# A change to a kernel

A Trainium2 kernel in raw Bass. Each change is traced through the code before it is run; then its result is given, and at the end why.

## The inputs

From the reference program:

~~~python
kernel_name = 'mk_xattn_ffn_d2_seqx_r4_99bfd0'
~~~

The reference program's inputs, by name, type and shape:

~~~text
x: float32 [8, 256, 256]
ctx_1024: float32 [8, 256, 256]
L0_xattn_in_proj_w: float32 [768, 256]
L0_xattn_in_proj_b: float32 [768]
L0_xattn_out_w: float32 [256, 256]
L0_xattn_out_b: float32 [256]
L0_ffn_router_w: float32 [16, 256]
L0_ffn_gate_up_w: float32 [16, 256, 512]
L0_ffn_down_w: float32 [16, 256, 256]
L0_ffn_shared_gate_w: float32 [512, 256]
L0_ffn_shared_up_w: float32 [512, 256]
L0_ffn_shared_down_w: float32 [256, 512]
L1_xattn_Wq: float32 [256, 256]
L1_xattn_bq: float32 [256]
L1_xattn_Wk: float32 [256, 256]
L1_xattn_bk: float32 [256]
L1_xattn_Wv: float32 [256, 256]
L1_xattn_bv: float32 [256]
L1_xattn_Wo: float32 [256, 256]
L1_xattn_bo: float32 [256]
L1_ffn_W_router: float32 [256, 8]
L1_ffn_b_router: float32 [8]
L1_ffn_W1: float32 [8, 256, 1024]
L1_ffn_b1: float32 [8, 1024]
L1_ffn_W2: float32 [8, 1024, 256]
L1_ffn_b2: float32 [8, 256]
~~~

## The kernel

This version passes the check below. Parts that the changes do not touch are left out, as marked.

~~~python
from contextlib import ExitStack
import concourse.bass as bass
from concourse import mybir
def xattn_moe_program(nc, a, out):
    F32, BF16, F16 = mybir.dt.float32, mybir.dt.bfloat16, mybir.dt.float16
    U32, I32 = mybir.dt.uint32, mybir.dt.int32
    ALU, ACT, AX = mybir.AluOpType, mybir.ActivationFunctionType, mybir.AxisListType
    ds = bass.ds
    P = 128
    N, D = a["x"].shape
    T = N // P
    KD = D // P
    TC = 4
    CW = TC * P
    NC = T // TC
# ... lines 16 to 27 left out
    NE = [16, 8]
    NS = [48, 39]
    QUAD = 4
    SPREAD = [[0, 1, 3, 4, 4], [0, 2, 3, 4, 5, 7, 8]]
    GROUPS = NC
# ... lines 33 to 36 left out
    WCOL = [KD * UPW[l] + HK[l] * D for l in range(2)]
    PIECES = 16
    PER = [PIECES // e for e in NE]
    PCOL = [WCOL[l] // PER[l] for l in range(2)]
    AHEAD = 5
# ... lines 42 to 47 left out
    with ctx:
        def sb(name, shape, dt=F32):
            return ctx.enter_context(nc.sbuf_tensor(name, shape, dt))
        def sem(name):
# ... lines 52 to 59 stand in the diff
        iota_e = consts[:, 3 * P:3 * P + 16]
        iota_c = consts[:, 3 * P + 16:3 * P + 32]
        iota_s = consts[:, 3 * P + 32:3 * P + 32 + 48]
        arena = sb("arena", [P, 38656])
        k_stack, q_stack = (arena[:, w:w + 8192].bitcast(F16).rearrange("p (h t) -> p h t", h=H // 2) for w in (0, 8192))
        k_parts, q_parts = ([arena[:, w + 1024 * u:w + 1024 * (u + 1)].bitcast(F16).rearrange("p (s m t) -> p s m t", s=PARTS, m=KD)
                             for u in range(2)] for w in (16384, 18432))
# ... lines 67 to 75 stand in the diff
        v_all = arena3[:, 0:T * H * V1].rearrange("p (t h c) -> p t h c", t=T, h=H)
        xnT_all = arena3[:, 0:KD * N].rearrange("p (k t) -> p k t", k=KD)
        ctxT = [arena4[:, 1024 * u:1024 * (u + 1)].rearrange("p (k t) -> p k t", k=KD) for u in range(2)]
        rows = [arena4[:, 256 * u:256 * (u + 1)] for u in range(2)]
        rowsT = [[arena4[:, 512 + 128 * (2 * u + part):640 + 128 * (2 * u + part)].bitcast(F16).rearrange("p (k t) -> p k t", k=KD)
                  for part in range(2)] for u in range(2)]
        hid = arena4[:, 1536:2560]
        gate_act = [arena4[:, 2048 + 256 * u:2304 + 256 * u] for u in range(2)]
        hidT = [[arena4[:, 2560 + 512 * (2 * u + part):3072 + 512 * (2 * u + part)].bitcast(F16).rearrange("p (k t) -> p k t", k=8)
                 for part in range(2)] for u in range(2)]
# ... lines 86 to 92 stand in the diff
        sh_gate, sh_up = (xn_buf[:, 1024 * u:1024 * (u + 1)].rearrange("p (k n) -> p k n", k=KD) for u in range(2))
        sh_down = xnT_buf[:, 0:1024].rearrange("p (k n) -> p k n", k=SHB)
# ... lines 95 to 101 stand in the diff
        wv, wo = att_w[:, 2], att_w[:, 3]
        wqk = arena4[:, 2048:3072].rearrange("p (w k d) -> p w k d", w=2, k=KD)
        wq, wk = wqk[:, 0], wqk[:, 1]
        bqk_raw, bqk = sb("bqk_raw", [P, 2, KD]), sb("bqk", [P, 2, KD])
        far = arena4[0:16, 3072:3584].bitcast(F16)
        bvo = sb("bvo", [P, 2, D])
        router_w = sb("router_w", [P, KD, 16])
        router_b = sb("router_b", [P, 16])
        stats = sb("stats", [P, TC, 6])
        mean_var = sb("mean_var", [P, TC, 2])
# ... lines 112 to 118 stand in the diff
        logits = sb("logits", [P, T, 16])
        top = sb("top", [P, T, 8])
        top_i = sb("top_i", [P, T, 8], U32)
        idx_f = sb("idx_f", [P, 2, T, 1])
        hot1, hot2, hot, cnt, run0, run1 = (arena4[:, 2560 + 256 * i:2560 + 256 * (i + 1)] for i in range(6))
        over = arena4[:, 4096:4352].rearrange("p (e c) -> p e c", c=16)
        tiles_e, end0, end1, base = (sb(n, [P, 16]) for n in ("tiles_e", "end0", "end1", "base"))
        slot_f = sb("slot_f", [P, 2, T])
        slot = sb("slot", [P, 2, T], I32)
        le = arena4[:, 4352:5120].rearrange("p (s e) -> p s e", e=16)
        exp_f = sb("exp_f", [P, 48])
        expert = sb("expert", [P, 48], I32)
        packed_f = sb("packed_f", [P, 48])
# ... lines 132 to 137 stand in the diff
        mx = [bank[:, 0], bank[:, 1]]
        sc = [bank[:, 2:4], bank[:, 4:6]]
# ... lines 140 to 151 stand in the diff
                kparts_ready qparts_ready v_ready chunk_step
# ... lines 153 to 165 stand in the diff
            s["gathered"] = [sem(f"gathered{g}_{l}") for g in range(2)]
            return s
        B = [block_sems(l) for l in range(2)]
        sh = {n: sem(f"sh_{n}") for n in ("w_in", "xT_kept", "gu_mm", "act", "hid", "d_mm", "x")}
        class Steps:
            def __init__(self, eng, s, start=0):
                self.eng, self.sem, self.start, self.n = eng, s, start, 0
            def then(self, ins):
                self.n += 1
                ins.then_inc(self.sem, 1)
                self.eng.wait_ge(self.sem, self.start + self.n)
        def after(eng, s, count):
            if not (isinstance(count, int) and count <= 0):
                eng.wait_ge(s, count)
# ... lines 180 to 188 left out
        def in_all_pairs(eng, n, step):
            step(0, 0)
            step(1, 1)
            with eng.Fori(1, n // 2 - 1) as j:
                for u in range(2):
                    step(j * 2 + u, u)
            for i in range(n // 2 * 2 - 2, n):
                step(i, i % 2)
# ... lines 197 to 215 left out
        def load_attention_weights(queue, l):
            s = B[l]
            w = a[f"att_w{l}"].rearrange("(q p) n -> p q n", p=P)
            queue.dma_start(att_w[:, 0:2].rearrange("p w k n -> p (w k) n"), w[:, 0:2 * KD]).then_inc(once["w_in"], 16)
            for g in range(2):
                queue.dma_start(bqk_raw[64 * g:64 * g + 64].rearrange("p b m -> p (b m)"),
                                a[f"bqk{l}"][64 * g:64 * g + 64].rearrange("(s r) c -> r s c", s=4)).then_inc(once["w_in"], 16)
            queue.dma_start(att_w[:, 2:4].rearrange("p w k n -> p (w k) n"), w[:, 2 * KD:4 * KD]).then_inc(once["w_in"], 16)
            for i in range(2):
                queue.dma_start(bvo[:, i], a[f"bvo{l}"][i:i + 1, :].to_broadcast([P, D])).then_inc(once["w_in"], 16)
# ... lines 226 to 231 stand in the diff
            def project(l):
                s = B[l]
                def load_context(c, u):
                    after(sp, s["v_mm"], c - 1)
                    sp.dma_start(ctxT[u], a["ctxT"].rearrange("(k p) t -> p k t", p=P)[:, :, ds(c * CW, CW)]).then_inc(s["ctx_in"][u], 16)
# ... lines 237 to 247 left out
                sp.wait_ge(once["far_set"], l + 1)
                for g in range(2):
                    sp.dma_start(k_stack[64 * g + KR:64 * g + KR + 1].rearrange("o h t -> o (h t)"), far).then_inc(once["far_in"], 16)
# ... lines 251 to 260 left out
            def route(l):
                s = B[l]
# ... lines 263 to 272 stand in the diff
                        if c == NC - 1:
                            sp.wait_ge(s["tr_mm"], 2 * NC)
                            sp.dma_start(sh_gate, a["sh_gate"].rearrange("(k p) n -> p k n", p=P)).then_inc(sh["w_in"], 16)
                            sp.wait_ge(s["r_mm"], c)
                            sp.dma_start(sh_down, a["sh_down"].rearrange("(k p) n -> p k n", p=P)).then_inc(sh["w_in"], 16)
                        sp.wait_ge(sh["xT_kept"], c * 16 + 16)
                    sp.wait_ge(s["xn_kept"], c * 16 + 16)
                    if l == 0 and c == NC - 1:
                        sp.dma_start(sh_up, a["sh_up"].rearrange("(k p) n -> p k n", p=P)).then_inc(sh["w_in"], 16)
                in_chunks(step)
            def load_weights0():
                s, up, dn, first = B[0], a["exp_up0"], a["exp_dn0"], KD * UPW[0]
# ... lines 285 to 291 stand in the diff
                                 up[q].rearrange("(k p) n -> p k n", p=P)).then_inc(s["w_staged"][q % 3], 16)
                    sp.dma_start(staged[0][q][:, first:WCOL[0]].rearrange("p (k n) -> p k n", k=HK[0]),
                                 dn[q].rearrange("(k p) n -> p k n", p=P)).then_inc(s["w_staged"][q % 3], 16)
            def load_weights1(lo, hi):
                s = B[1]
                for q in range(lo, hi):
# ... lines 298 to 300 left out
                    if q > AHEAD or stager[q] >= 0:
                        sp.wait_ge(s["w_lo"], max(stager[q], q - AHEAD - 1) + 1)
# ... lines 303 to 327 stand in the diff
            load_x(0)
# ... lines 329 to 336 stand in the diff
                if l == 0:
                    load_weights0()
# ... lines 339 to 350 stand in the diff
            def project(l):
                s = B[l]
                pe.wait_ge(once["wqk_ready"], (l + 1) * 2)
                if l:
                    pe.wait_ge(B[0]["y_ready"], NS[0])
# ... lines 356 to 381 left out
            def attend(l):
# ... lines 383 to 403 left out
                def scores(i, p):
                    half, kv = p // KW, p % KW
                    if p == 0:
                        if i == 0:
                            pe.wait_ge(once["far_in"], (l + 1) * 2 * 16)
# ... lines 409 to 415 left out
                def values(i, u, half):
# ... lines 417 to 427 left out
                def turn_back(i):
                    pe.wait_ge(s["raw_ready"], i + 1)
# ... lines 430 to 498 left out
            def dispatch(l):
                s, E = B[l], NE[l]
# ... lines 501 to 506 stand in the diff
                    pe.wait_ge(sh["w_in"], 3 * 16)
                    pe.wait_ge(sh["xT_kept"], NC * 16)
# ... lines 509 to 525 left out
            def experts(l):
                s, S = B[l], NS[l]
                UB, KW = UPW[l] // P, HK[l]
                if l == 0:
                    pe.wait_ge(sh["hid"], NC * SHB)
                    pe.wait_ge(sh["x"], NC)
# ... lines 532 to 538 stand in the diff
                    each = 4 * WCOL[l]
                    return [pe.snap((digits // NE[l] ** k) % NE[l] * each, min_val=0, max_val=(NE[l] - 1) * each) for k in range(n)]
# ... lines 541 to 568 left out
                def may_turn(i, u):
                    pe.wait_ge(s["rows_in"][u], (i // 2 + 1) * 16)
# ... lines 571 to 592 left out
                def second_product(e, u, n):
                    k, (w, x) = n // len(PASSES), PASSES[n % len(PASSES)]
                    last = mm(yP[u], hidT[u][x][:, k], weights(e, 1, w, k * D, D), start=n == 0, stop=n == n_second - 1)
                    if n == n_second - 1:
                        last.then_inc(s["dn_mm"], 1)
# ... lines 598 to 632 left out
                for i in range(S // QUAD * QUAD - QUAD, S):
                    step(i, i % QUAD)
                e_last = experts_of(S - 1, 1)[0]
                may_finish(S - 1)
# ... lines 637 to 642 stand in the diff
                route(l)
                if l == 0:
                    shared(0, 0)
                dispatch(l)
# ... lines 647 to 652 stand in the diff
            fn = nc.scalar.activation
            def project(l):
                s = B[l]
                def root(c):
                    act.wait_ge(s["var_ready"], c + 1)
                    fn(std[:], var_eps[:], ACT.Sqrt).then_inc(s["sd_ready"], 1)
                def step(c, u):
# ... lines 660 to 666 left out
                    fn(xnT[u], trT, ACT.Copy).then_inc(s["xT_ready"], 1)
# ... lines 668 to 674 left out
                act.wait_ge(once["w_in"], (l + 1) * W_IN)
                if l:
                    act.wait_ge(B[0]["y_ready"], NS[0])
                fn(wqk.rearrange("p w k (a r s) -> p (w k a) r s", r=HD, s=4),
                   att_w[:, 0:2].rearrange("p w k (a s r) -> p (w k a) r s", s=4, r=HD), ACT.Copy, scale=AS).then_inc(once["wqk_ready"], 1)
                fn(bqk[:].rearrange("p b m -> p (b m)"), bqk_raw[:].rearrange("p b m -> p (b m)"), ACT.Copy, scale=AS).then_inc(once["wqk_ready"], 1)
                act.wait_ge(once["wqk_ready"], (l + 1) * 2)
                root(0)
                in_chunks(step)
            def attend(l):
# ... lines 685 to 687 left out
                def step(i, u):
                    first = isinstance(i, int) and i == 0
                    for p in range(NP):
# ... lines 691 to 698 left out
                        fn(dst.rearrange("p (b w) -> p b w", b=2), sc[p % 2], ACT.Exp, scale=SCALE / AS ** 2).then_inc(s["exp_done"], 1)
                        if p == max(NP - 2, 1) and not first:
# ... lines 701 to 707 stand in the diff
                    fn(attT[:].rearrange("p k t -> p (k t)"), misc[:, 0:D], ACT.Copy).then_inc(s["atT_ready"], 1)
                act.wait_ge(s["kparts_ready"], NC)
                act.wait_ge(s["qparts_ready"], NC)
                in_all_pairs(act, T, step)
                copy_attention(T - 1)
            def route(l):
                s = B[l]
                def root(c):
                    act.wait_ge(s["var_ready"], NC + c + 1)
                    fn(std[:], var_eps[:], ACT.Sqrt).then_inc(s["sd_ready"], 1)
                def step(c, u):
# ... lines 719 to 724 left out
                    fn(xnT[u], trT, ACT.Copy).then_inc(s["xT_ready"], 1)
                    if l:
                        cut_all_high1(c, c + 1)
                if l:
                    act.wait_ge(s["x_att"], T)
                root(0)
                in_chunks(step)
            def make_gates(l):
                s = B[l]
                act.wait_ge(s["routed"], 1)
                if l == 0:
                    fn(gates[:], top[:, :, 0:2], ACT.Sigmoid).then_inc(once["gates_ready"], 1)
                else:
                    fn(gap[:], gap[:], ACT.Exp).then_inc(once["gates_ready"], 1)
            def shared(c, u):
                for m in range(SHB):
                    act.wait_ge(sh["gu_mm"], (c * SHB + m) * 2 + 1)
# ... lines 742 to 749 stand in the diff
                if l == 0:
                    act.wait_ge(s["w_staged"][q % 3], (q // 3 + 1) * 32)
                else:
                    act.wait_ge(s["w_staged"][q % (AHEAD + 1)], (q // (AHEAD + 1) + 1) * 16)
                fn(wts[l][:, ds(q * 2, 1)].rearrange("p o c -> p (o c)"), staged[l][q], ACT.Copy, scale=WS).then_inc(s["w_hi"], 1)
# ... lines 755 to 765 stand in the diff
                act.wait_ge(s["xt_mm"], i + 1)
                after(act, s["up_mm"], 2 * (i - 1))
                fn(rowsT[u][0].rearrange("p k t -> p (k t)"), rowsTP[u], ACT.Copy).then_inc(s["rows_hi"], 1)
            def experts0():
                s, S = B[0], NS[0]
# ... lines 771 to 775 left out
                def gate(i, u):
                    act.wait_ge(s["up_mm"], 2 * i + 1)
                    after(act, s["hid_v"], i - 1)
                    fn(gate_act[u], upP[u][:, 0, 0:D], ACT.Silu, scale=1 / WS).then_inc(s["hid_a"], 1)
# ... lines 780 to 783 left out
            def experts1():
                s, S = B[1], NS[1]
# ... lines 786 to 790 left out
                def hidden(i, u):
                    act.wait_ge(s["b1_in"][u], (i // 2 + 1) * 16)
                    for half in range(2):
# ... lines 794 to 798 left out
                        last.then_inc(s["hid_a"], 1)
# ... lines 800 to 804 left out
            for l in range(2):
# ... lines 806 to 809 left out
                if l == 0:
                    act.wait_ge(B[0]["x_att"], T)
                    in_chunks(shared)
                    experts0()
# ... lines 814 to 819 stand in the diff
            own = [Steps(dve, B[l]["step"]) for l in range(2)]
            def normalise(l, c, u, chain, n, free):
                for t in range(TC):
                    last = v.bn_stats(stats[:, t], x_res[:, ds(c * TC + t, 1)].rearrange("p o d -> p (o d)"))
# ... lines 824 to 827 left out
                v.tensor_scalar(var_eps[:], mean_var[:, :, 1], EPS, None, ALU.add).then_inc(B[l]["var_ready"], 1)
# ... lines 829 to 835 left out
            def project(l):
# ... lines 837 to 842 left out
                chain = Steps(dve, s["chunk_step"])
# ... lines 844 to 864 left out
                dve.wait_ge(once["w_in"], (l + 1) * W_IN)
                dve.wait_ge(once["ones_set"], l + 1)
                in_chunks(step)
            def attend(l):
# ... lines 869 to 872 left out
                def maxima(i, u, lo, hi):
                    after(dve, s["nmt_mm"], i - 1)
                    for m in range(lo, hi):
                        dve.wait_ge(s["max_mm"], i * NM + m + 1)
                        v.tensor_reduce(neg_max[u][:, column(m * HM):column(m * HM) + 2 * HM - 1:2], mx[m % 2].rearrange("p (h k) -> p h k", h=HM),
                                        AX.X, ALU.max, negate=True).then_inc(s["max_read"], 1)
                def keep_maxima(i):
                    dve.wait_ge(s["nmt_mm"], i + 1)
                    after(dve, s["shift_in"], i * 2 * 16)
                    v.tensor_scalar(neg_maxT[:], misc[0:H, 0:P], 1 / SHIFT, None, ALU.mult).then_inc(s["nm_ready"], 1)
                def divide(i):
# ... lines 884 to 888 left out
                    v.tensor_tensor(att[:].rearrange("p (h d) -> p h d", h=H), sums[:, :, 0:HD],
                                    inv_den[:].to_broadcast([P, H, HD]), ALU.mult).then_inc(s["norm_done"], 1)
                def add(i):
                    dve.wait_ge(s["op_mm"], i + 1)
                    x = x_res[:, ds(i, 1)].rearrange("p o d -> p (o d)")
                    v.tensor_tensor(x, misc[:, 0:D], x, ALU.add).then_inc(s["x_att"], 1)
# ... lines 895 to 909 left out
                v.memset(attP, 0.0).then_inc(s["v_ready"], 1)
# ... lines 911 to 917 left out
            def route(l):
                s, E = B[l], NE[l]
                chain = Steps(dve, s["chunk_step"], NC * 3)
# ... lines 921 to 925 left out
                def step(c, u):
# ... lines 927 to 931 left out
                    v.tensor_tensor(logits[:, ds(c * TC, TC), 0:E], rP[u][:, 0:TC * E].rearrange("p (t e) -> p t e", t=TC),
                                    router_b[:, 0:E].rearrange("p (o e) -> p o e", o=1).to_broadcast([P, TC, E]),
                                    ALU.add).then_inc(s["lg_ready"], 1)
# ... lines 935 to 941 left out
                dve.wait_ge(s["x_att"], T)
                prepare(0, 0)
                in_chunks(step)
            def dispatch(l):
                s, E, S = B[l], NE[l], NS[l]
                chain = own[l]
# ... lines 948 to 951 left out
                if l == 0:
                    chain.then(v.tensor_copy(idx_f[:, 0], top_i[:, :, 0:1]))
                    v.tensor_copy(idx_f[:, 1], top_i[:, :, 1:2]).then_inc(s["routed"], 1)
                    dve.wait_ge(s["routed"], 1)
                else:
                    chain.then(v.tensor_copy(idx_f[:, 0], top_i[:, :, 0:1]))
                    chain.then(v.tensor_copy(idx_f[:, 1], top_i[:, :, 1:2]))
                    v.tensor_tensor(gap[:], top[:, :, 1], top[:, :, 0], ALU.subtract).then_inc(s["routed"], 1)
                v.tensor_tensor(h1, over_t(iota_e[:, 0:E]), idx_f[:, 0].to_broadcast([P, T, E]), ALU.is_equal)
                chain.then(v.tensor_tensor(h2, over_t(iota_e[:, 0:E]), idx_f[:, 1].to_broadcast([P, T, E]), ALU.is_equal))
# ... lines 962 to 968 stand in the diff
                    v.tensor_copy(dst[:, 0:d], src[:, 0:d])
                    chain.then(v.tensor_tensor(dst[:, d:T], src[:, d:T], src[:, 0:T - d], ALU.add))
# ... lines 971 to 994 left out
                chain.then(v.tensor_tensor(other, other, over_t(base[:, 0:E]), ALU.add))
                chain.then(v.tensor_tensor(other, posP[:, 0:T * E].rearrange("p (t e) -> p t e", t=T), other, ALU.add))
                for i, h in enumerate((h1, h2)):
                    chain.then(v.tensor_tensor(cn, h, other, ALU.mult))
# ... lines 999 to 1009 stand in the diff
                    dve.wait_ge(sh["act"], c * SHB + m + 1)
                    if m == 0:
                        after(dve, sh["d_mm"], c - 1)
                    v.tensor_tensor(sh_hid[u][:, m], suP[m % 2], hid[:, (m % 2) * 512:(m % 2 + 1) * 512], ALU.mult).then_inc(sh["hid"], 1)
# ... lines 1014 to 1016 left out
                v.tensor_tensor(x, sdP, x, ALU.add).then_inc(sh["x"], 1)
            def cut_low(l, q):
# ... lines 1019 to 1021 left out
                v.scalar_tensor_tensor(out=low, in0=staged[l][q], scalar=WS, in1=high, op0=ALU.mult, op1=ALU.subtract).then_inc(s["w_lo"], 1)
            def row_parts(l, i, u):
                s = B[l]
                dve.wait_ge(s["rows_hi"], i + 1)
                v.tensor_tensor(rowsT[u][1].rearrange("p k t -> p (k t)"), rowsTP[u], rowsT[u][0].rearrange("p k t -> p (k t)"),
                                ALU.subtract).then_inc(s["rowsT_ready"], 1)
            def hidden_parts(l, h, dst, count):
# ... lines 1029 to 1031 left out
                v.tensor_tensor(dst[1], h, dst[0], ALU.subtract).then_inc(s["hidT_ready"], 1)
            def keep_result(l, i, u):
                s = B[l]
                dve.wait_ge(s["dn_mm"], i + 1)
                after(dve, s["y_stored"][u], (i // 2) * 16)
                if l == 0:
                    v.tensor_scalar(y_rows[u], yP[u], 1 / (WS * HS[0]), None, ALU.mult).then_inc(s["y_ready"], 1)
# ... lines 1039 to 1045 stand in the diff
                    dve.wait_ge(s["up_mm"], 2 * i + 2)
                    dve.wait_ge(s["hid_a"], i + 1)
                    after(dve, s["hidT_ready"], 2 * i)
                    v.scalar_tensor_tensor(out=hid[:, 0:D], in0=upP[u][:, 1, 0:D], scalar=HS[0] / WS, in1=gate_act[u],
                                           op0=ALU.mult, op1=ALU.mult).then_inc(s["hid_v"], 1)
                    dve.wait_ge(s["hid_v"], i + 1)
                    after(dve, s["dn_mm"], i - 1)
                    hidden_parts(0, hid[:, 0:D], [hidT[u][part][:, 0:KD].rearrange("p k t -> p (k t)") for part in range(2)], i)
                def hidden1(i, u):
                    after(dve, s["dn_mm"], i - 1)
                    for half in range(2):
                        dve.wait_ge(s["hid_a"], 2 * i + half + 1)
                        hidden_parts(1, hid[:, half * 512:(half + 1) * 512],
                                     [hidT[u][part][:, half * 4:half * 4 + 4].rearrange("p k t -> p (k t)") for part in range(2)],
                                     2 * i + half)
                hidden = hidden1 if l else hidden0
                def step(i, u):
                    if not (isinstance(i, int) and i + 2 >= S):
                        row_parts(l, i + 2, u)
                    if not (isinstance(i, int) and i < 1):
                        keep_result(l, i - 1, 1 - u)
                    if not (isinstance(i, int) and i + 1 >= S):
                        hidden(i + 1, 1 - u)
                row_parts(l, 0, 0)
                row_parts(l, 1, 1)
                hidden(0, 0)
                in_all_pairs(dve, S, step)
                keep_result(l, S - 1, (S - 1) % 2)
            def combine(l, g):
# ... lines 1075 to 1081 stand in the diff
                                                      in1=x_res[:, t], op0=ALU.mult, op1=ALU.add)
                        if i == 1:
                            last.then_inc(s["x_ffn"], 1)
                    if i == 0:
# ... lines 1086 to 1091 stand in the diff
                route(l)
                dispatch(l)
# ... lines 1094 to 1113 stand in the diff
                    pool.wait_ge(s["xn_ready"], c + 1)
# ... lines 1115 to 1150 stand in the diff
    from concourse import mybir as mb
    from concourse.bass_utils import run_bass_kernel_spmd as run
# ... lines 1153 to 1187 left out
~~~

## The check

Each version is built for the chip and then run in the instruction-level simulator with its race detector on. The run must end, and the outputs must be finite and agree with the reference within bounds. A version can fail by a data race, a semaphore race, a deadlock, NaN or inf, wrong values, a read of memory that it has not written, or a refusal by the build. The simulator fills memory that was never written with NaN and refuses most reads of bytes that still belong to an earlier tile.

## Change 1, to the kernel above

~~~diff
--- before.py
+++ after.py
@@ -52,8 +52,9 @@
             return ctx.enter_context(nc.semaphore(name))
         def dram(name, shape, dt):
             return nc.dram_tensor(name, shape, dt, kind="Internal").ap()
-        slot_in = dram("slot_in", (NS[0] * P, D), F32)
-        slot_out = [dram(f"slot_out{l}", (NS[l] * P, D), F32) for l in range(2)]
+        xn_d = [dram(f"xn_d{l}", (N, D), F32) for l in range(2)]
+        ranked_d = dram("ranked_d", (3 * N, D), F32)
+        sum_d = dram("sum_d", (N + P, D), F32)
         x_res = sb("x_res", [P, T, D])
         consts = sb("consts", list(a["consts"].shape))
         ident, ltri, ones = consts[:, 0:P], consts[:, P:2 * P], consts[:, 2 * P:3 * P]
@@ -67,9 +68,12 @@
         arena2, arena3, arena4 = arena[:, 24576:28672], arena[:, 28672:33024], arena[:, 33024:38656]
         wts_bytes = arena[:, :].bitcast(mybir.dt.uint8)
         wts = [arena[:, 0:PIECES * PCOL[l]].bitcast(F16).rearrange("p (q c) -> p q c", c=PCOL[l]) for l in range(2)]
-        keep_at = [20480, 28672]
-        xn_all = [arena[:, w:w + T * D].rearrange("p (t d) -> p t d", t=T) for w in keep_at]
-        FREE = [keep_at[l] // PCOL[l] for l in range(2)]
+        INV_AT = [19968, 18432]
+        inv_col = [arena[:, w:w + 2048].bitcast(F16).rearrange("p (i b) -> p i b", b=P) for w in INV_AT]
+        inv_one = [arena[:, w + 2048:w + 2048 + T * S].bitcast(F16).rearrange("p (i s) -> p i s", s=S) for w, S in zip(INV_AT, NS)]
+        inv_two = [arena[:, w + 2048 + T * S:w + 2048 + 3 * T * S].bitcast(F16).rearrange("p (i v s) -> p i v s", v=2, s=S)
+                   for w, S in zip(INV_AT, NS)]
+        INV_PIECE = [INV_AT[l] // PCOL[l] for l in range(2)]
         y_got = arena[:, 20480:20480 + 2 * T * D].rearrange("p (t s d) -> p t s d", t=T, s=2)
         probs = [arena2[:, 1024 * i:1024 * (i + 1)] for i in range(4)]
         sh_hid = [arena2[:, 2048 * u:2048 * (u + 1)].rearrange("p (m t) -> p m t", m=SHB) for u in range(2)]
@@ -86,7 +90,6 @@
         y_rows = [arena4[:, 4608 + 256 * u:4864 + 256 * u] for u in range(2)]
         b2_row = [arena4[:, 5120 + 256 * u:5376 + 256 * u] for u in range(2)]
         b1_col = [arena4[:, 1024 + 8 * u:1032 + 8 * u] for u in range(2)]
-        zeros = arena4[:, 5120:5376]
         xn_buf, xnT_buf = sb("xn_buf", [P, 2048]), sb("xnT_buf", [P, 2048])
         xn = [xn_buf[:, 1024 * u:1024 * (u + 1)].rearrange("p (t d) -> p t d", t=TC) for u in range(2)]
         xnT = [xnT_buf[:, 1024 * u:1024 * (u + 1)].rearrange("p (k t) -> p k t", k=KD) for u in range(2)]
@@ -95,7 +98,7 @@
         place = lambda l, q: arena[:, q * PCOL[l]:(q + 1) * PCOL[l]]
         staged0 = [(arena4[:, 0:1536], place(0, 12) if q < 8 else arena4[:, 2560:4096], place(0, 11) if q < 9 else arena4[:, 4096:5632])[q % 3]
                    for q in range(PIECES)]
-        staged1 = [place(1, FREE[1] - 1 - q % AHEAD) if q < AHEAD + 3 else (xn_buf, xnT_buf, arena4)[(q - AHEAD - 3) % 3][:, 0:PCOL[1]] for q in range(PIECES)]
+        staged1 = [place(1, PIECES - 1 - q % AHEAD) if q < AHEAD + 3 else (xn_buf, xnT_buf, arena4)[(q - AHEAD - 3) % 3][:, 0:PCOL[1]] for q in range(PIECES)]
         staged = [staged0, staged1]
         stager = [q - AHEAD if AHEAD <= q < AHEAD + 3 else q - 3 if q >= AHEAD + 6 else -1 for q in range(PIECES)]
         att_w = sb("att_w", [P, 4, KD, D])
@@ -112,7 +115,7 @@
         var_eps, std, rstd = (sb(n, [P, TC]) for n in ("var_eps", "std", "rstd"))
         neg_max = [sb(f"neg_max{u}", [P, H]) for u in range(2)]
         neg_maxT = sb("neg_maxT", [H, P], F16)
-        att_raw = sb("att_raw", [P, 512])
+        att_raw = arena[:, 20480:20992]
         inv_den = sb("inv_den", [P, H, 1])
         att = sb("att", [P, D])
         attT = sb("attT", [P, KD, P])
@@ -132,6 +135,14 @@
         packed = sb("packed", [P, 48], I32)
         gates = sb("gates", [P, T, 2])
         gap = sb("gap", [P, T])
+        iota_b, pcol = sb("iota_b", [P, P], F16), sb("pcol", [P, 1])
+        inv_val = sb("inv_val", [P, 2 * T, 2], F16)
+        gate_two = sb("gate_two", [P, 2 * T, 2], F16)
+        tile_col = sb("tile_col", [P, 2, 2 * T], I32)
+        pad_row, pad_far = sb("pad_row", [P, 48]), sb("pad_far", [P, 48])
+        at_f = sb("at_f", [P, 48])
+        get_i, put_i = sb("get_i", [P, 48], I32), sb("put_i", [P, 48], I32)
+        slot_gate = sb("slot_gate", [P, 48])
         bank = ctx.enter_context(nc.psum_tensor("bank", [P, 8, 512], F32))
         trT = bank[:, 0:2]
         kP, vP, qP = bank[:, 2:4], bank[:, 4:6], bank[:, 6:8]
@@ -140,12 +151,13 @@
         attP, misc = bank[:, 6], bank[:, 7]
         rP = [bank[:, 2], bank[:, 3]]
         posP, cntP = bank[:, 4], bank[:, 5]
+        invP, gateP = cntP, posP
         sgP, suP = [bank[:, 0], bank[:, 1]], [bank[:, 2], bank[:, 3]]
         sdP = bank[:, 6:8]
         upP = [bank[:, 2 * u:2 * u + 2] for u in range(2)]
         yP = [bank[:, 4 + u, 0:D] for u in range(2)]
         rowsTP = [bank[:, 6 + u, 0:D] for u in range(2)]
-        once = {n: sem(n) for n in ("consts_in", "zeros_set", "ones_set", "far_set", "far_in", "w_in", "wqk_ready", "gates_ready", "cnt_mm", "slots_zeroed", "out_stored")}
+        once = {n: sem(n) for n in ("consts_in", "ones_set", "far_set", "far_in", "w_in", "wqk_ready", "gates_ready", "cnt_mm", "iota_ready", "sum_in", "out_stored")}
         x_in = [sem(f"x_in{c}") for c in range(min(NC, 2))]
         def block_sems(l):
             names = """var_ready sd_ready xn_ready bo_added k_mm v_mm tr_mm q_mm k_hi xT_ready q_hi
@@ -153,13 +165,15 @@
                 max_mm max_read nmt_mm nm_ready shift_in sc_mm exp_done pv_mm raw_ready ott_mm norm_step
                 norm_done at_mm atT_ready op_mm x_att
                 r_mm lg_ready xn_kept
-                step routed scattered
+                step routed
                 w_hi w_lo xt_mm rows_hi rowsT_ready up_mm hid_a hidT_ready dn_mm y_ready x_ffn""".split()
             s = {n: sem(f"{n}_{l}") for n in names}
             s["k_in"], s["q_in"] = ([sem(f"{n}_in{u}_{l}") for u in range(2)] for n in "kq")
             s["ctx_in"] = [sem(f"ctx_in{u}_{l}") for u in range(2)]
             if l == 0:
                 s["hid_v"] = sem("hid_v_0")
+            else:
+                s["y_step"] = sem("y_step_1")
             s["w_staged"] = [sem(f"w_staged{u}_{l}") for u in range(AHEAD + 1 if l else 3)]
             for n in ("rows_in", "y_stored") + (("b1_in", "b2_in") if l else ()):
                 s[n] = [sem(f"{n}{u}_{l}") for u in range(2)]
@@ -226,6 +240,9 @@
             queue.dma_start(router_w[:, :, 0:NE[l]],
                             a[f"router_w{l}"].rearrange("(k p) e -> p k e", p=P)).then_inc(once["w_in"], 16)
             queue.dma_start(router_b[:, 0:NE[l]], a[f"router_b{l}"].to_broadcast([P, NE[l]])).then_inc(once["w_in"], 16)
+        COUNTED, INVERTED = [2, 4], [3, 5]
+        GATED = 6
+        by_token = lambda x, c: x.rearrange("(t p) d -> p t d", p=P)[:, c * TC:(c + 1) * TC]
         block = ctx.enter_context(nc.Block())
         @block.sync
         def _(sp):
@@ -263,10 +280,12 @@
                 sp.wait_ge(s["x_att"], T)
                 if l:
                     load_weights1(0, AHEAD)
+                    sp.dma_start(sum_d[N:N + P, :], x_res[:, 0]).then_inc(once["sum_in"], 16)
                 def step(c, u):
                     sp.wait_ge(s["xn_ready"], NC + c + 1)
-                    sp.dma_start(xn_all[l][:, ds(c * TC, TC)].rearrange("p t d -> p (t d)"),
-                                 xn[u].rearrange("p t d -> p (t d)")).then_inc(s["xn_kept"], 16)
+                    sp.dma_start(by_token(xn_d[l], c), xn[u]).then_inc(s["xn_kept"], 16)
+                    if l:
+                        sp.dma_start(by_token(sum_d[0:N], c), x_res[:, c * TC:(c + 1) * TC]).then_inc(once["sum_in"], 16)
                     if l == 0:
                         sp.wait_ge(s["xT_ready"], NC + c + 1)
                         sp.dma_start(xnT_all[:, :, ds(c * CW, CW)], xnT[u]).then_inc(sh["xT_kept"], 16)
@@ -285,7 +304,6 @@
                 for q in range(PIECES):
                     if q == 9:
                         sp.wait_ge(s["routed"], 3)
-                        sp.wait_ge(once["slots_zeroed"], T * 16)
                     if q >= 3:
                         sp.wait_ge(s["w_lo"], q - 2)
                     sp.dma_start(staged[0][q][:, 0:first].rearrange("p (k n) -> p k n", k=KD),
@@ -303,25 +321,24 @@
                     w, k = (a["exp_up1"], KD) if q % 2 == 0 else (a["exp_dn1"], HK[1])
                     sp.dma_start(staged[1][q].rearrange("p (k n) -> p k n", k=k),
                                  w[q // 2].rearrange("(k p) n -> p k n", p=P)).then_inc(s["w_staged"][q % (AHEAD + 1)], 16)
-            def experts(l):
-                s, S = B[l], NS[l]
+            def load_biases():
+                s, S = B[1], NS[1]
                 sp.wait_ge(s["routed"], 3)
                 sp.wait_ge(s["w_lo"], PIECES)
                 def step(i, u):
-                    if l == 1:
-                        e = sp.value_load(expert[0:1, ds(i, 1)], min_val=0, max_val=NE[l] - 1)
-                        after(sp, s["hid_a"], (i - 1) * 2)
-                        sp.dma_start(b1_col[u], a["exp_b1"][ds(e, 1)].rearrange("o p k -> p (o k)")).then_inc(s["b1_in"][u], 16)
-                    if not (isinstance(i, int) and i < 2):
-                        store_rows(i - 2, u)
-                    if l == 1:
-                        sp.dma_start(b2_row[u], a["exp_b2"][ds(e, 1)].to_broadcast([P, D])).then_inc(s["b2_in"][u], 16)
-                def store_rows(i, u):
-                    sp.wait_ge(s["y_ready"], i + 1)
-                    sp.dma_start(slot_out[l][ds(i * P, P), :], y_rows[u]).then_inc(s["y_stored"][u], 16)
+                    e = sp.value_load(expert[0:1, ds(i, 1)], min_val=0, max_val=NE[1] - 1)
+                    after(sp, s["hid_a"], (i - 1) * 2)
+                    sp.dma_start(b1_col[u], a["exp_b1"][ds(e, 1)].rearrange("o p k -> p (o k)")).then_inc(s["b1_in"][u], 16)
+                    after(sp, s["y_ready"], i - 1)
+                    sp.dma_start(b2_row[u], a["exp_b2"][ds(e, 1)].to_broadcast([P, D])).then_inc(s["b2_in"][u], 16)
                 in_all_pairs(sp, S, step)
-                for i in range(S - 2, S):
-                    store_rows(i, i % 2)
+            def load_results():
+                s = B[0]
+                for u in range(2):
+                    sp.wait_ge(s["y_stored"][u], (NS[0] + 1 - u) // 2 * 16)
+                for c in range(NC):
+                    for i in range(2):
+                        sp.dma_start(y_got[:, c * TC:(c + 1) * TC, i], by_token(ranked_d[(i + 1) * N:(i + 2) * N], c)).then_inc(s["gathered"][c % 2], 16)
             def load_x(c):
                 of_chunk = slice(c * TC, (c + 1) * TC)
                 sp.dma_start(x_res[:, of_chunk], a["x"].rearrange("(t p) d -> p t d", p=P)[:, of_chunk]).then_inc(x_in[min(c, 1)], 16)
@@ -329,8 +346,7 @@
             sp.dma_start(consts[:], a["consts"]).then_inc(once["consts_in"], 16)
             for l in range(2):
                 if l:
-                    for u in range(2):
-                        sp.wait_ge(B[0]["y_stored"][u], NS[0] // 2 * 16)
+                    load_results()
                 project(l)
                 attend(l)
                 route(l)
@@ -339,12 +355,11 @@
                     load_attention_weights(sp, 1)
                 else:
                     load_weights1(AHEAD, PIECES)
-                experts(l)
-            for g in range(GROUPS):
-                sp.wait_ge(B[1]["x_ffn"], (g + 1) * T // GROUPS)
-                of_group = slice(g * T // GROUPS, (g + 1) * T // GROUPS)
-                sp.dma_start(out.rearrange("(t p) d -> p t d", p=P)[:, of_group], x_res[:, of_group]).then_inc(once["out_stored"], 16)
-            sp.wait_ge(once["out_stored"], GROUPS * 16)
+                    load_biases()
+            for u in range(2):
+                sp.wait_ge(B[1]["y_stored"][u], (NS[1] + 1 - u) // 2 * 16)
+            sp.dma_start(out[0:N // 2].rearrange("(p r) d -> p (r d)", p=P), sum_d[0:N // 2].rearrange("(p r) d -> p (r d)", p=P)).then_inc(once["out_stored"], 16)
+            sp.wait_ge(once["out_stored"], 2 * 16)
         @block.tensor
         def _(pe):
             mm, tr = nc.tensor.matmul, nc.tensor.transpose
@@ -501,6 +516,17 @@
                 pe.wait_ge(s["routed"], 2)
                 mm(posP[:, 0:T * E], ltri, hot[:, 0:T * E], start=True, stop=True)
                 mm(cntP[:, 0:T * E], ones, hot[:, 0:T * E], start=True, stop=True).then_inc(once["cnt_mm"], 1)
+            def invert(l):
+                s, S = B[l], NS[l]
+                pe.wait_ge(s["routed"], 4)
+                for i in range(2 * T):
+                    last = mm(invP[:, 0:2 * S], inv_col[l][:, i], inv_two[l][:, i].rearrange("p v s -> p (v s)"), start=i == 0, stop=i == 2 * T - 1)
+                last.then_inc(once["cnt_mm"], 1)
+                if l:
+                    pe.wait_ge(s["routed"], 6)
+                    for i in range(2 * T):
+                        last = mm(gateP[:, 0:2 * S], inv_col[l][:, i], inv_two[l][:, i].rearrange("p v s -> p (v s)"), start=i == 0, stop=i == 2 * T - 1)
+                    last.then_inc(once["cnt_mm"], 1)
             def shared(c, u):
                 s = B[0]
                 if c == 0:
@@ -532,7 +558,7 @@
                 else:
                     pe.wait_ge(s["xT_ready"], 2 * NC)
                     pe.wait_ge(s["lg_ready"], NC)
-                pe.wait_ge(s["routed"], 3)
+                pe.wait_ge(s["routed"], 7 if l else 5)
                 pe.wait_ge(s["w_lo"], PIECES)
                 def experts_of(i, n):
                     digits = pe.value_load(packed[0:1, ds(i, 1)], min_val=0, max_val=NE[l] ** (QUAD + 2) - 1)
@@ -637,6 +663,8 @@
                 for n in range(n_second):
                     second_product(e_last, (S - 1) % 2, n)
             pe.wait_ge(once["consts_in"], 16)
+            mm(bank[:, 6, 0:P], ones, ltri, start=True, stop=True)
+            mm(bank[:, 7, 0:1], ltri, ones[:, 0:1], start=True, stop=True).then_inc(once["cnt_mm"], 1)
             for l in range(2):
                 project(l)
                 attend(l)
@@ -647,6 +675,10 @@
                 if l == 0:
                     for c in range(1, NC):
                         shared(c, c % 2)
+                        if c == NC - 2:
+                            invert(0)
+                else:
+                    invert(1)
                 experts(l)
         @block.scalar
         def _(act):
@@ -701,7 +733,7 @@
                             copy_attention(i - 1)
                     act.wait_ge(s["pv_mm"], 2 * (i + 1))
                     after(act, s["ott_mm"], i)
-                    fn(att_raw[:], attP, ACT.Copy).then_inc(s["raw_ready"], 1)
+                    fn(att_raw, attP, ACT.Copy).then_inc(s["raw_ready"], 1)
                 def copy_attention(i):
                     act.wait_ge(s["at_mm"], i + 1)
                     after(act, s["op_mm"], i)
@@ -742,8 +774,8 @@
                     after(act, sh["hid"], c * SHB + m - 1)
                     fn(hid[:, (m % 2) * 512:(m % 2 + 1) * 512], sgP[m % 2], ACT.Silu).then_inc(sh["act"], 1)
                     q = c * SHB + m
-                    if q == FREE[0]:
-                        act.wait_ge(B[0]["scattered"], 2 * T * 16)
+                    if q == INV_PIECE[0]:
+                        act.wait_ge(once["cnt_mm"], INVERTED[0])
                     cut_high(0, q)
             def cut_high(l, q):
                 s = B[l]
@@ -755,11 +787,11 @@
             def cut_all_high1(lo, hi):
                 s = B[1]
                 for q in range(lo, hi):
-                    before = [r for r in range(q) if FREE[1] - 1 - r % AHEAD == q and r < AHEAD + 3]
+                    before = [r for r in range(q) if PIECES - 1 - r % AHEAD == q and r < AHEAD + 3]
                     if before:
                         act.wait_ge(s["w_lo"], before[-1] + 1)
-                    if q == FREE[1]:
-                        act.wait_ge(s["scattered"], 2 * T * 16)
+                    if q == INV_PIECE[1]:
+                        act.wait_ge(once["cnt_mm"], GATED)
                     cut_high(1, q)
             def row_parts(l, i, u):
                 s = B[l]
@@ -814,6 +846,9 @@
                 else:
                     cut_all_high1(NC, PIECES)
                     experts1()
+            for u in range(2):
+                act.wait_ge(B[1]["y_stored"][u], (NS[1] + 1 - u) // 2 * 16)
+            act.dma_start(out[N // 2:N].rearrange("(p r) d -> p (r d)", p=P), sum_d[N // 2:N].rearrange("(p r) d -> p (r d)", p=P)).then_inc(once["out_stored"], 16)
         @block.vector
         def _(dve):
             v = nc.vector
@@ -962,7 +997,7 @@
                 v.tensor_tensor(ha, h1, h2, ALU.add).then_inc(s["routed"], 1)
                 if l == 0:
                     shared(0, 0)
-                dve.wait_ge(once["cnt_mm"], l + 1)
+                dve.wait_ge(once["cnt_mm"], COUNTED[l])
                 chain.then(v.tensor_copy(cn, cntP[:, 0:T * E].rearrange("p (t e) -> p t e", t=T)))
                 src, dst = cn, r0
                 for d in STEPS(T):
@@ -999,11 +1034,48 @@
                     chain.then(v.reduce_sum(slot_f[:, i], cn, axis=AX.X))
                 v.tensor_copy(slot[:], slot_f[:]).then_inc(s["routed"], 1)
                 if l == 1:
+                    inverse(1)
+                    inverse_read(1)
                     dve.wait_ge(once["gates_ready"], l + 1)
-                    dve.wait_ge(s["routed"], 3)
                     chain.then(v.tensor_scalar(slot_f[:, 0], gap[:], 1.0, None, ALU.add))
                     chain.then(v.reciprocal(gates[:, :, 0], slot_f[:, 0]))
                     chain.then(v.tensor_tensor(gates[:, :, 1], gates[:, :, 0], gap[:], ALU.mult))
+                    by_rank = gates[:].rearrange("p t i -> p i t")
+                    two = gate_two[:].rearrange("p (i t) v -> p i t v", i=2)
+                    chain.then(v.tensor_copy(two[:, :, :, 0], by_rank))
+                    chain.then(v.tensor_tensor(two[:, :, :, 1], by_rank, two[:, :, :, 0], ALU.subtract))
+                    inverse_values(1, gate_two).then_inc(s["routed"], 1)
+                    dve.wait_ge(once["cnt_mm"], GATED)
+                    v.reduce_sum(slot_gate[:, 0:S], gateP[:, 0:2 * S].rearrange("p (v s) -> p s v", v=2), axis=AX.X).then_inc(s["routed"], 1)
+            def inverse_values(l, values):
+                n, S = 2 * T, NS[l]
+                return v.tensor_tensor(inv_two[l], inv_one[l].rearrange("p i (o s) -> p i o s", o=1).to_broadcast([P, n, 2, S]),
+                                       values[:].rearrange("p i (v o) -> p i v o", o=1).to_broadcast([P, n, 2, S]), ALU.mult)
+            def inverse(l):
+                s, chain, n, S = B[l], own[l], 2 * T, NS[l]
+                dve.wait_ge(s["routed"], 3)
+                flat = slot[:].rearrange("p i t -> p (i t)")
+                v.tensor_scalar(tile_col[:, 0], flat, 7, None, ALU.logical_shift_right)
+                chain.then(v.tensor_scalar(tile_col[:, 1], flat, P - 1, None, ALU.bitwise_and))
+                of_slot = lambda k, m: tile_col[:, k].rearrange("p (i o) -> p i o", o=1).to_broadcast([P, n, m])
+                v.tensor_tensor(inv_col[l], iota_b[:].rearrange("p (o b) -> p o b", o=1).to_broadcast([P, n, P]), of_slot(1, P), ALU.is_equal)
+                chain.then(v.tensor_tensor(inv_one[l], iota_b[:, 0:S].rearrange("p (o s) -> p o s", o=1).to_broadcast([P, n, S]), of_slot(0, S), ALU.is_equal))
+                inverse_values(l, inv_val).then_inc(s["routed"], 1)
+            def inverse_read(l):
+                s, chain, S = B[l], own[l], NS[l]
+                dve.wait_ge(once["cnt_mm"], INVERTED[l])
+                p_of, tile_of = invP[:, 0:S], invP[:, S:2 * S]
+                v.tensor_scalar(pad_row[:, 0:S], tile_of, 0.0, pcol[:], ALU.is_equal, ALU.mult)
+                if l:
+                    v.tensor_scalar(pad_far[:, 0:S], tile_of, 0.0, float(N), ALU.is_equal, ALU.mult)
+                chain.then(v.tensor_scalar(at_f[:, 0:S], tile_of, float(P), None, ALU.mult))
+                chain.then(v.tensor_tensor(at_f[:, 0:S], at_f[:, 0:S], pad_row[:, 0:S], ALU.add))
+                chain.then(v.tensor_tensor(put_i[:, 0:S], at_f[:, 0:S], p_of, ALU.add))
+                chain.then(v.tensor_scalar(get_i[:, 0:S], put_i[:, 0:S], N - 1, None, ALU.bitwise_and))
+                if l:
+                    chain.then(v.tensor_tensor(put_i[:, 0:S], get_i[:, 0:S], pad_far[:, 0:S], ALU.add))
+                dve.wait_ge(s["routed"], 4)
+                v.tensor_copy(at_f[:, 0:S], p_of).then_inc(s["routed"], 1)
             def shared(c, u):
                 for m in range(SHB):
                     dve.wait_ge(sh["gu_mm"], (c * SHB + m) * 2 + 2)
@@ -1039,7 +1111,9 @@
                 else:
                     dve.wait_ge(s["b2_in"][u], (i // 2 + 1) * 16)
                     v.scalar_tensor_tensor(out=y_rows[u], in0=yP[u], scalar=1 / (WS * HS[1]), in1=b2_row[u],
-                                           op0=ALU.mult, op1=ALU.add).then_inc(s["y_ready"], 1)
+                                           op0=ALU.mult, op1=ALU.add).then_inc(s["y_step"], 1)
+                    dve.wait_ge(s["y_step"], i + 1)
+                    v.tensor_scalar(y_rows[u], y_rows[u], slot_gate[:, ds(i, 1)], None, ALU.mult).then_inc(s["y_ready"], 1)
             def experts(l):
                 s, S = B[l], NS[l]
                 def hidden0(i, u):
@@ -1075,7 +1149,7 @@
                 s = B[l]
                 chain = own[l]
                 dve.wait_ge(once["gates_ready"], l + 1)
-                dve.wait_ge(s["gathered"][g % 2], (g // 2 + 1) * 2 * T // GROUPS * 16)
+                dve.wait_ge(s["gathered"][g % 2], (g // 2 + 1) * 2 * 16)
                 for i in range(2):
                     for t in range(g * T // GROUPS, (g + 1) * T // GROUPS):
                         last = v.scalar_tensor_tensor(out=x_res[:, t], in0=y_got[:, t, i], scalar=gates[:, t, i:i + 1],
@@ -1086,6 +1160,13 @@
                         chain.then(last)
                 dve.wait_ge(s["x_ffn"], (g + 1) * T // GROUPS)
             dve.wait_ge(once["consts_in"], 16)
+            dve.wait_ge(once["cnt_mm"], 1)
+            v.tensor_copy(iota_b[:], bank[:, 6, 0:P]).then_inc(once["iota_ready"], 1)
+            v.tensor_copy(pcol[:], bank[:, 7, 0:1]).then_inc(once["iota_ready"], 1)
+            dve.wait_ge(once["iota_ready"], 2)
+            v.tensor_copy(inv_val[:, :, 0], pcol[:].to_broadcast([P, 2 * T])).then_inc(once["iota_ready"], 1)
+            v.tensor_copy(inv_val[:, :, 1], iota_b[:, T:3 * T]).then_inc(once["iota_ready"], 1)
+            dve.wait_ge(once["iota_ready"], 4)
             for l in range(2):
                 project(l)
                 attend(l)
@@ -1094,20 +1175,20 @@
                 if l == 0:
                     for c in range(1, NC):
                         shared(c, c % 2)
+                        if c == 1:
+                            inverse(0)
+                        if c == NC - 2:
+                            inverse_read(0)
                 else:
                     for q in range(NC, PIECES):
                         cut_low(1, q)
                 experts(l)
-            for g in range(GROUPS):
-                combine(1, g)
         @block.gpsimd
         def _(pool):
             pool.memset(far, SHIFT).then_inc(once["far_set"], 1)
-            pool.memset(zeros, 0.0).then_inc(once["zeros_set"], 1)
             for l in range(2):
                 s = B[l]
                 if l == 0:
-                    pool.wait_ge(once["zeros_set"], 1)
                     pool.memset(v_all, 1.0).then_inc(once["ones_set"], 1)
                 pool.wait_ge(once["w_in"], (l + 1) * W_IN)
                 def add_bias(c, u):
@@ -1115,36 +1196,34 @@
                     x = x_res[:, ds(c * TC, TC)]
                     pool.tensor_tensor(x, x, bvo[:, 1:2].to_broadcast([P, TC, D]), ALU.add).then_inc(s["bo_added"], 1)
                 in_pairs(pool, NC, add_bias)
-                if l == 0:
-                    n = NS[0] // T
-                    for i in range(T):
-                        pool.wait_ge(s["x_att"], i + 1)
-                        pool.dma_start(slot_in[ds(i * n * P, n * P), :].rearrange("(p r) d -> p r d", p=P),
-                                       zeros.rearrange("p (o w) -> p o w", o=1).to_broadcast([P, n, D])).then_inc(once["slots_zeroed"], 16)
-                pool.wait_ge(once["slots_zeroed"], T * 16)
+                S = NS[l]
                 pool.wait_ge(s["xn_kept"], NC * 16)
-                pool.wait_ge(s["routed"], 3)
-                for t in range(T):
-                    for i in range(2):
-                        pool.indirect_dma_start(slot_in, bass.IndirectOffsetOnAxis(ap=slot[:, i, t:t + 1], axis=0),
-                                                xn_all[l][:, t], None).then_inc(s["scattered"], 16)
-                pool.wait_ge(s["scattered"], 2 * T * 16)
+                pool.wait_ge(s["routed"], 5)
+                if l:
+                    pool.wait_ge(once["sum_in"], (NC + 1) * 16)
                 pool.wait_ge(s["w_lo"], PIECES if l == 0 else PIECES - 2)
-                def load_rows(i, u):
+                def get(i):
                     after(pool, s["xt_mm"], i - 1)
-                    pool.dma_start(rows[u], slot_in[ds(i * P, P), :]).then_inc(s["rows_in"][u], 16)
-                in_all_pairs(pool, NS[l], load_rows)
-                for u in range(2):
-                    pool.wait_ge(s["y_stored"][u], (NS[l] + 1 - u) // 2 * 16)
-                if l == 0:
+                    pool.indirect_dma_start(rows[i % 2], None, xn_d[l],
+                                            bass.IndirectOffsetOnAxis(ap=get_i[:, i:i + 1], axis=0)).then_inc(s["rows_in"][i % 2], 16)
+                def put(i):
+                    pool.wait_ge(s["y_ready"], i + 1)
+                    to = bass.IndirectOffsetOnAxis(ap=put_i[:, i:i + 1], axis=0)
+                    if l == 0:
+                        pool.indirect_dma_start(ranked_d, to, y_rows[i % 2], None).then_inc(s["y_stored"][i % 2], 16)
+                    else:
+                        after(pool, s["y_stored"][1 - i % 2], (i + 1) // 2 * 16)
+                        pool.indirect_dma_start(sum_d, to, y_rows[i % 2], None, compute_op=ALU.add).then_inc(s["y_stored"][i % 2], 16)
+                LEAD = 5
+                for i in range(S + LEAD):
+                    if i < S:
+                        get(i)
+                    if i >= LEAD:
+                        put(i - LEAD)
+                if l == 0:
+                    pool.wait_ge(s["dn_mm"], S)
                     pool.memset(far, SHIFT).then_inc(once["far_set"], 1)
                     pool.memset(v_all, 1.0).then_inc(once["ones_set"], 1)
-                for g in range(GROUPS):
-                    after(pool, s["gathered"][g % 2], g // 2 * 2 * T // GROUPS * 16)
-                    for t in range(g * T // GROUPS, (g + 1) * T // GROUPS):
-                        for i in range(2):
-                            pool.indirect_dma_start(y_got[:, t, i], None, slot_out[l],
-                                                    bass.IndirectOffsetOnAxis(ap=slot[:, i, t:t + 1], axis=0)).then_inc(s["gathered"][g % 2], 16)
 def kernel(**inputs):
     import numpy as np
     import concourse.bacc as bacc
~~~

### Trace

1. The diff, hunk by hunk:
   - DRAM: `slot_in`/`slot_out` go; `xn_d`, `ranked_d` (3N rows) and `sum_d` (N+P rows) come.
   - Arena: `xn_all` goes; `inv_col`, `inv_one`, `inv_two` come at 19968 / 18432. `zeros` goes, `staged1` moves to pieces 15..11, `att_raw` moves to arena 20480:20992.
   - Small SBUF tiles are added (`iota_b`, `pcol`, `inv_val`, `gate_two`, `get_i`, `put_i`, `slot_gate`). `invP` is bank 5, `gateP` bank 4.
   - Semaphores: `iota_ready`, `sum_in`, `y_step` added; `zeros_set`, `slots_zeroed`, `scattered` removed. `cnt_mm` thresholds change.
   - sync: keeps go to `xn_d`/`sum_d`; `experts` becomes `load_biases`; `load_results` fills `y_got`; output comes from `sum_d`.
   - tensor: two start-up products and `invert`. scalar: new cut waits and half the output. vector: `inverse`, `inverse_read`, a gate multiply, a new `gathered` count, start-up copies.
   - gpsimd: indirect `get`/`put` with `LEAD = 5`, final gathers removed.

2. Sizes. `NS[0]` = 48 with 16 experts fits 2T+16, and the 256-wide `hot` buffers hold T*16, so T = 16, N = 2048, NC = GROUPS = 4. `inv_*` for layer 0 ends at 19968+2048+2304 = 24320; for layer 1 at 18432+2048+1872 = 22352. Pieces: PCOL = 1536 and 2048, so INV_PIECE = 13 and 9, both exact starts. Staged piece 11 begins at 22528, above 22352. No overlap.

3. Does a weight cut overwrite `inv_*` early? `cnt_mm` rises start-up 1, count 2, invert 3, count 4, invert 5, gates 6. `INVERTED[0]` = 3 gates piece 13, which is shared chunk 3, m = 1; PE runs `invert(0)` after chunk 2, so it can be reached. Layer 1 piece 9 waits 6, and DVE's dispatch needs only earlier scalar work. This closes.

4. Banks 4 and 5. Experts write `yP` there after `routed` 5 (layer 0) or 7 (layer 1). Layer 1 increments: `gap` 1, `ha` 2, `slot` 3, `inverse_values` 4, `inverse_read` 5, gate values 6, `slot_gate` 7. The last PSUM readers precede those counts. Banks 6 and 7 of the start-up products are read before DVE does any project work.

5. Index meaning, granting that `ltri` is strict as the position sum suggests (its data is not printed). `inv_val` holds p and 16..47. A real slot's row is (16 + 16i + t)*128 + p, inside rows 2048..6143 of `ranked_d`; a pad gets its own partition number, 0..127. Masking with 2047 gives the token. Layer 1 pads get 2048+p, inside `sum_d`. Gate pads are zero. One PSUM input per two-tensor VectorE operation, as the Trainium skill requires; GpSimd touches no PSUM.

6. Can `LEAD = 5` hang? At i = 10, `get(10)` needs `xt_mm` ≥ 9, so tile 8 turned; puts 0..4 are already issued. DVE frees the buffer of tile 8 in step 4, behind `keep_result(3)`, which needs put 1. Then `put(5)` needs tile 5, whose result follows `row_parts(8)`; rows through 10 are requested. At the end i = 48..52 issues the last five puts. The printed lines show no cycle.

7. Layer 1 accumulation. `put(i)` waits `y_stored[1 - i % 2]` at `(i + 1) // 2 * 16`: i = 1 wants 16 on slot 0, i = 2 wants 16 on slot 1, i = 38 wants 19*16 on slot 1. Each equals every earlier put of that parity, so the adds are serial. `sum_in` waits for all five stores.

8. Layer 0 puts. Do two in flight write the same bytes? `put(i)` and `put(i+1)` use different parities and no wait orders them. Pads of different tiles on one partition both name dump row p; trailing unused tiles name all 128. These rows are never loaded, so values do not suffer. It remains a possible unordered write to DRAM, depending on the routing and on how indirect destinations are tracked.

9. `load_results`. After `y_stored` is complete, SP runs:
   `for c in range(NC): for i in range(2): ... .then_inc(s["gathered"][c % 2], 16)`
   With NC = 4, `gathered[0]` gets c = 0 (two DMAs, 32) and c = 2 (two more, total 64); `gathered[1]` gets c = 1 and 3. Nothing waits between c = 0 and c = 2, so all eight DMAs may be in flight.

10. The consumer is `dve.wait_ge(s["gathered"][g % 2], (g // 2 + 1) * 2 * 16)`. For g = 0 it is 32 out of an eventual 64. Could the c = 2 pair contribute? Does SP's queue order prevent it? The Trainium skill's DMA page says completion is not FIFO per issuing engine, that HWDGE increments arrive per engine, and warns exactly that two in-flight DMAs sharing a semaphore can fill one another's count. So 32 may be made partly of c = 2's increments while part of c = 0's `y_got` is stale.

11. Did something close this before? The removed gpsimd block had `after(pool, s["gathered"][g % 2], g // 2 * 2 * T // GROUPS * 16)`, which held group 2 until group 0 had all 128. That wait went with the block; `load_results` has no counterpart. For g = 2 and g = 3 the wait is the full 64, which is sound; g = 0 and g = 1 are exposed. The earlier `y_stored` waits order the loads only after the scatters, not against each other.

12. Output: SP and scalar each store half after `y_stored` 20*16 and 19*16 for 39 tiles; SP waits both at 32, a full total. Sound.

13. Weighing: index arithmetic, banks and slot turns close. The dump-row overlap is possible and touches unread rows. The ambiguous `gathered` waits occur at the start of layer 1 whatever the data, with two unordered sources on one semaphore. The forecast is a semaphore race there.

Verdict before the run: it fails with a semaphore race (chance of passing: 13 in 100).

### Result

The version failed with a data race.

~~~text
RaceCondition: Single-core race (core 0)
WRITE(ranked_d) without proper synchronization with prior op WRITE(ranked_d) that updates y_stored0_0 to 320, but this WRITE only waited on y_stored0_0 >= 304. Both are SDMA packets (numbered per (queue, engine) ring, over the whole run, in the order their producers registered them): prior is packet #82 on SWDGE queue 0 (qPoolDynamic) engine 8; current is packet #84 on SWDGE queue 0 (qPoolDynamic) engine 8: same ring (engine 8), but no packet from #82 up to (not including) #84 carries DMB or WB, and a bit on the later packet itself orders nothing before it. Remedy: DMB or WB on the earlier pac [cut]
Prior Instruction I-11093 :  PL DMACopy out=[dt.float32@ranked_d_set:[[256, 6144], [1, 256]]] in=[dt.float32@arena_set+37632:[[38656, 128], [1, 256]], dt.int32@put_i_set+38:[[48, 128], [1, 1]], R[Pool_last_index_11091]] queue=qPoolDynamic mode=Copy oob_is_err=True cce_op=AluOpType.bypass single_packet=False ant_dge_precooked=False  update:S[y_stored0_0]+=16
Current Instruction I-11101 :  PL DMACopy out=[dt.float32@ranked_d_set:[[256, 6144], [1, 256]]] in=[dt.float32@arena_set+37888:[[38656, 128], [1, 256]], dt.int32@put_i_set+39:[[48, 128], [1, 1]], R[Pool_last_index_11099]] queue=qPoolDynamic mode=Copy oob_is_err=True cce_op=AluOpType.bypass single_packet=False ant_dge_precooked=False  update:S[y_stored1_0]+=16
~~~

## Trying a fix

Step 8 found it: `put(39)` writes `ranked_d` having waited `y_stored0_0` only to 304, while `put(38)` takes it to 320. The remedy text is cut. Layer 1's wait must cover both layers. Steps 9 to 11's `gathered` sharing, the same missing order, is mended too.

~~~diff
--- before.py
+++ after.py
@@ -338,4 +338,5 @@
                     sp.wait_ge(s["y_stored"][u], (NS[0] + 1 - u) // 2 * 16)
                 for c in range(NC):
+                    after(sp, s["gathered"][c % 2], c // 2 * 2 * 16)
                     for i in range(2):
                         sp.dma_start(y_got[:, c * TC:(c + 1) * TC, i], by_token(ranked_d[(i + 1) * N:(i + 2) * N], c)).then_inc(s["gathered"][c % 2], 16)
@@ -1210,8 +1211,8 @@
                     pool.wait_ge(s["y_ready"], i + 1)
                     to = bass.IndirectOffsetOnAxis(ap=put_i[:, i:i + 1], axis=0)
+                    after(pool, s["y_stored"][1 - i % 2], (i + 1) // 2 * 16)
                     if l == 0:
                         pool.indirect_dma_start(ranked_d, to, y_rows[i % 2], None).then_inc(s["y_stored"][i % 2], 16)
                     else:
-                        after(pool, s["y_stored"][1 - i % 2], (i + 1) // 2 * 16)
                         pool.indirect_dma_start(sum_d, to, y_rows[i % 2], None, compute_op=ALU.add).then_inc(s["y_stored"][i % 2], 16)
                 LEAD = 5
~~~

Each put now waits for every earlier put of the other parity, and the result buffer's turn orders its own parity. Chunks 2 and 3 load only after their semaphore holds 32. Both waits concern transfers already issued, so they add no cycle. Layer 1 was not reached in the failing run; its aliases in the arena and left-out lines remain the main risk. Chance of passing: 77 in 100.

The patched version passed the check.

The run confirms the patch with both waits together; it was not run on a chip. The dump-row fault is cured with more order than needed: even layer 0 scatters sharing no row now wait, so their overlap is lost. "Layer 1's wait must cover both layers" is too strong, since separate dump rows would also do. The wait in `load_results` was not tested alone.

## Why change 1 failed

Within one ring a later write is not ordered after an earlier write, so a completion wait has to stand between scatters that can name one row; the Trainium skill's DMA page says the same of one engine or queue. Before the change, `slot_out[l][ds(i * P, P), :]` gave each tile its own block. On a chip likely nothing is harmed (not run): `load_results` never reads rows 0..127.

The trace in hindsight. Step 8 set the fault aside because "values do not suffer", though the check fails on an unordered write whether or not anyone reads it. "Depending on the routing" was left uncounted: 48*128 = 6144 slots less 4096 real rows leave 2048 pads for 128 dump rows. Step 13 then ranked it below `gathered`, although the puts run in layer 0, before `load_results` issues a single load.

Steps 9 to 11 describe a second fault that the failing run never reached. Where a wait counts DMA increments, an increment that it did not count is safe only when ordered after that wait or after the increments it counted; the later chunk's loads had neither. By the rule that step 10 cites it is real on a chip; not run. The patched version supplies the order.

Step 6 misplaces one item: in DVE's step 4, `row_parts(l, i + 2, u)` precedes `keep_result(3)`, so tile 6's parts stand behind `keep_result(2)` and put 0. Its conclusion is unaffected.

To carry over. When a scatter sends padding to shared dump rows, count pads against dump rows and check that a completion wait orders every two scatters that can name one row; rows nobody reads still count as a race for the checker.
